# A change to a kernel

A Trainium2 kernel in raw Bass. Each change is traced through the code before it is run; then its result is given, and at the end why.

## The inputs

From the reference program:

~~~python
kernel_name = 'mk_xattn_ffn_d2_seqx_r8_2cc354'
~~~

The reference program's inputs, by name, type and shape:

~~~text
x: float32 [2, 512, 128]
ctx_1024: float32 [2, 77, 128]
L0_xattn_Wq: float32 [128, 128]
L0_xattn_bq: float32 [128]
L0_xattn_Wk: float32 [128, 128]
L0_xattn_bk: float32 [128]
L0_xattn_Wv: float32 [128, 128]
L0_xattn_bv: float32 [128]
L0_xattn_scale: float32 [1, 1, 128]
L0_ffn_Wr: float32 [8, 128]
L0_ffn_W1: float32 [8, 512, 128]
L0_ffn_W2: float32 [8, 128, 256]
L1_xattn_Wq: float32 [128, 128]
L1_xattn_Wkv: float32 [128, 256]
L1_ffn_W1: float32 [512, 128]
L1_ffn_b1: float32 [512]
L1_ffn_W2: float32 [128, 512]
L1_ffn_b2: float32 [128]
~~~

## The kernel

This version passes the check below. Parts that the changes do not touch are left out, as marked.

~~~python
import concourse.bass as bass
from concourse import mybir
from contextlib import ExitStack
import numpy as np
P = 128
B, N_TOK, C = 2, 512, 128
CTX = 77
HEADS = 16
HEAD_DIM = C // HEADS
EXPERTS, FFN = 8, 256
TILES = N_TOK // P
CHUNKS_PER_EXPERT = FFN // P
CHUNKS = EXPERTS * CHUNKS_PER_EXPERT
FF1 = 4 * C
FF1_CHUNKS = FF1 // P
# ... lines 16 to 19 left out
LN_EPS = 1e-5
# ... lines 21 to 29 left out
def build(nc, x, pack, rows, w1, w2, ternary_w, out):
# ... lines 31 to 33 left out
    with ctx:
        def sb(name, shape, dt=f32):
            return ctx.enter_context(nc.sbuf_tensor(name, shape, dt))
        def sem(name):
            return ctx.enter_context(nc.semaphore(name))
        def bank(name):
            return ctx.enter_context(nc.psum_tensor(name, [P, 512], f32))
        def per_half(name, shape, dt=f32):
            return [sb(f"{name}_{h}", shape, dt) for h in range(B)]
# ... lines 43 to 47 left out
        x_in = per_half("x_in", [P, TILES, C])
        def packed(name):
            a, b = PACK[name]
            return small[:, a:b]
        ctxT, ident = packed("ctxT"), packed("ident")
# ... lines 53 to 73 left out
        bq_inv_sp = sb("bq_inv_sp", [P, 1])
# ... lines 75 to 88 left out
        v1 = sb("v1", [CTX, B, C])
        LN = range(8)
        ln_stats = [sb(f"ln_stats_{i}", [P, TILES, 6]) for i in LN]
# ... lines 92 to 104 stand in the diff
        q_inv_eps = per_half("q_inv_eps", [P, TILES])
        den = per_half("den", [P, TILES, HEADS])
# ... lines 107 to 113 stand in the diff
        top8_at = per_half("top8_at", [P, TILES, 8], u32)
        gap = per_half("gap", [P, TILES])
        gap_tanh = per_half("gap_tanh", [P, TILES])
# ... lines 117 to 121 left out
        routeT = per_half("routeT", [2 * EXPERTS, N_TOK], f32r)
        moeT = [sb("moeT", [P, N_TOK])] * B
        x2 = per_half("x2", [P, TILES, C])
# ... lines 125 to 147 stand in the diff
        acc_ps = bank("acc_ps")
# ... lines 149 to 154 stand in the diff
        w1_in = [sem(f"w1_in_{e}") for e in range(EXPERTS)]
        w2_in = [sem(f"w2_in_{e}") for e in range(EXPERTS)]
        ones_set, powers_set, v_ones_set = sem("ones_set"), sem("powers_set"), sem("v_ones_set")
        scale_row_ps, scale_read = sem("scale_row_ps"), sem("scale_read")
# ... lines 159 to 165 left out
        k1T_ps_ready, k1T_ready = sem("k1T_ps_ready"), sem("k1T_ready")
        wqk_ps_ready, wqk_ready = sem("wqk_ps_ready"), sem("wqk_ready")
        v1_ps_ready, v1_ready = sem("v1_ps_ready"), sem("v1_ready")
# ... lines 169 to 198 stand in the diff
            sem("ff_ps_ready"), sem("gelu_ready"), sem("gelu_hi_ready"), sem("gelu_lo_ready"))
        y_ps_ready, y_ready, y_stored = sem("y_ps_ready"), sem("y_ready"), sem("y_stored")
        dve_chain, act_chain, pool_chain = sem("dve_chain"), sem("act_chain"), sem("pool_chain")
        def ln_index(layer, h, which):
            return 4 * layer + 2 * h + which
        block = ctx.enter_context(nc.Block())
        @block.sync
        def _(sp_q):
# ... lines 207 to 219 stand in the diff
                sp_q.wait_ge(y_ready, h + 1)
                sp_q.dma_start(out[:, h, :], yT[h][:, :]).then_inc(y_stored, 16)
            sp_q.wait_ge(y_stored, 16 * B)
        @block.gpsimd
        def _(pool):
            nc.gpsimd.memset(ones[:, :], 1.0).then_inc(ones_set, 1)
            nc.gpsimd.memset(half_power[:, :], 0.5).then_inc(powers_set, 1)
            nc.gpsimd.memset(neg_half_power[:, :], -0.5).then_inc(powers_set, 1)
# ... lines 228 to 236 stand in the diff
                                        ALU.pow).then_inc(k_factor_ready, 1)
            def q_root(h):
# ... lines 239 to 241 left out
            def w_lo(e):
                pool.wait_ge(w_hi_ready, 2 * e + 2)
                nc.gpsimd.tensor_tensor(w1_lo[:, e, :], w1_raw[:, e % RAW, :], w1_hi[:, e, :].bitcast(f32),
                                        ALU.subtract).then_inc(w_lo_ready, 1)
# ... lines 246 to 282 stand in the diff
                act.wait_ge(w1_in[e], 16)
                nc.scalar.activation(w1_hi[:, e, :], w1_raw[:, e % RAW, :], ACT.Copy).then_inc(w_hi_ready, 1)
                act.wait_ge(w2_in[e], 16)
                nc.scalar.activation(w2_hi[:, e, :, :], w2_raw[:, e % RAW, :, :], ACT.Copy).then_inc(w_hi_ready, 1)
# ... lines 287 to 313 left out
            def abs_sums():
                act.wait_ge(tw_in, 16)
                for i in range(2):
                    if i:
                        act.wait_ge(abs_ready, i)
# ... lines 319 to 330 stand in the diff
                nc.scalar.activation(q_sq[h][:, :], q_act[h][:, :], ACT.Square).then_inc(q_sq_ready, 1)
# ... lines 332 to 352 stand in the diff
                if n >= HL:
                    act.wait_ge(w2_done, n - HL + 1)
                nc.scalar.activation(hid_hi[n % HL][:, :], hid[n % AB][:, :], ACT.Copy).then_inc(hid_hi_ready, 1)
            def read_acc(h):
                act.wait_ge(acc_ready, h + 1)
                nc.scalar.activation(moeT[h][:, :], acc_ps[:, :], ACT.Copy).then_inc(moeT_ready, 1)
            def softmax_exp(h):
                act.wait_ge(s_shift_ready, h + 1)
                nc.scalar.activation(s_exp[h][:, :, :], s_shift[h][:, :, :], ACT.Exp,
                                     scale=float(1.0 / np.sqrt(C))).then_inc(s_exp_ready, 1)
            def read_probsT(h):
                act.wait_ge(probsT_ps_ready, h + 1)
                nc.scalar.activation(probsT[h][:, :], side1[0:CTX, :], ACT.Copy).then_inc(probsT_ready, 1)
            def ff_gelu(h, c):
                k = FF1_CHUNKS * h + c
                act.wait_ge(ff_ps_ready, k + 1)
                if h:
                    act.wait_ge(gelu_lo_ready, k - FF1_CHUNKS + 1)
# ... lines 371 to 451 stand in the diff
            links = [0]
# ... lines 453 to 456 left out
            def ln_begin(src, i):
                for t in range(TILES):
                    last = nc.vector.bn_stats(ln_stats[i][:, t, :], src[:, t, :])
                link(last)
# ... lines 461 to 473 stand in the diff
                                                    op0=ALU.max, op1=ALU.add))
# ... lines 475 to 504 left out
            def select_round():
                nc.vector.tensor_tensor(select[:, :, :],
                                        ident[0:2 * EXPERTS, 0:EXPERTS].unsqueeze(2).broadcast_to([2 * EXPERTS, EXPERTS, P]),
                                        ident[0:2 * EXPERTS, EXPERTS:2 * EXPERTS].unsqueeze(2).broadcast_to([2 * EXPERTS, EXPERTS, P]),
                                        ALU.add).then_inc(select_ready, 1)
            def q_second(h):
                dve.wait_ge(q_relu_ready, h + 1)
                nc.vector.tensor_scalar(q_act[h][:, :], q_relu[h][:, :], eps_inv_sp[:, :], None, ALU.add).then_inc(q_act_ready, 1)
            def q_third(h):
                dve.wait_ge(q_sq_ready, h + 1)
                nc.vector.tensor_tensor(q_cube[h][:, :], q_sq[h][:, :], q_act[h][:, :], ALU.mult).then_inc(q_cube_ready, 1)
            def att0_begin(h):
                dve.wait_ge(att0_ps_ready, h + 1)
                link(nc.vector.reciprocal(q_rec[h][:, :], side0[:, 0:TILES]))
                nc.vector.tensor_tensor(q_ratio[h][:, :], side0[:, TILES:2 * TILES], q_rec[h][:, :],
                                        ALU.mult).then_inc(q_ratio_ready, 1)
            def att0_end(h):
# ... lines 522 to 530 left out
                for i, ps in enumerate((side0[:, P:P + 2 * KV_COLS], side1[:, 0:2 * KV_COLS])):
                    nd = ps.rearrange("p (t c) -> p t c", t=2)[:, :, 0:C]
                    last = nc.vector.tensor_tensor(
# ... lines 534 to 536 left out
                        ALU.mult)
                last.then_inc(att0_read, 1)
                dve.wait_ge(att0_read, h + 1)
# ... lines 540 to 546 stand in the diff
                lg = side1[:, 0:TILES * EXPERTS].rearrange("p (t e) -> p t e", t=TILES)
# ... lines 548 to 554 left out
            def route_weights(h):
# ... lines 556 to 572 left out
                nc.vector.tensor_tensor(route_hl[h][:, :, EXPERTS:2 * EXPERTS], route[h][:, :, :],
                                        route_hl[h][:, :, 0:EXPERTS].bitcast(f32), ALU.subtract).then_inc(route_ready, 1)
            def route_T(h):
                dve.wait_ge(routeT_ps_ready, h + 1)
# ... lines 577 to 588 stand in the diff
                    dve.wait_ge(w2_done, n - HL + 1)
                nc.vector.tensor_tensor(hid_lo[n % HL][:, :], hid[n % AB][:, :], hid_hi[n % HL][:, :].bitcast(f32),
                                        ALU.subtract).then_inc(hid_lo_ready, 1)
# ... lines 592 to 596 left out
            def ternary(i):
# ... lines 598 to 600 left out
                nc.vector.scalar_tensor_tensor(out=tern[:, i, :], in0=tw_raw[:, i, :], scalar=t_hi[:, i:i + 1],
                                               in1=below[:, :], op0=ALU.is_gt, op1=ALU.subtract).then_inc(tern_ready, 1)
            def add_moe(h):
                dve.wait_ge(moe_ps_ready, h + 1)
                nc.vector.tensor_tensor(x2[h][:, :, :], side0[:, :].rearrange("p (t c) -> p t c", t=TILES),
                                        x1[h][:, :, :], ALU.add).then_inc(x2_ready, 1)
                dve.wait_ge(x2_ready, h + 1)
            def softmax_shift(h):
                dve.wait_ge(score_ps_ready, h + 1)
                sc = side0[:, 0:TILES * CTX].rearrange("p (t k) -> p t k", t=TILES)
# ... lines 611 to 628 stand in the diff
                                        ALU.subtract).then_inc(xn4_lo_ready, 1)
            def ff_rest(h, c):
                k = FF1_CHUNKS * h + c
                dve.wait_ge(gelu_hi_ready, k + 1)
                nc.vector.tensor_tensor(gelu_lo[c][:, :], gelu[c][:, :], gelu_hi[c][:, :].bitcast(f32),
# ... lines 634 to 713 stand in the diff
            xn4_rest(1)
            for c in range(FF1_CHUNKS):
                ff_rest(1, c)
# ... lines 717 to 726 stand in the diff
                nc.tensor.matmul(gate_ps[1][:, 0:C], ones[0:1, :], row_sb[:, 4 * C:5 * C],
# ... lines 728 to 746 left out
            def head_sums():
# ... lines 748 to 753 left out
                last.then_inc(kvh_ps_ready, 1)
# ... lines 755 to 766 stand in the diff
                pe.wait_ge(q_sq_ready, h + 1)
# ... lines 768 to 770 left out
                for t in range(TILES):
                    last = nc.tensor.matmul(side0[:, TILES + t:TILES + t + 1], q_six[h][:, t * P:(t + 1) * P], ones[:, 0:1],
# ... lines 773 to 783 stand in the diff
                pe.wait_ge(logits_read, h + 1)
# ... lines 785 to 788 left out
            def spread(g):
# ... lines 790 to 794 left out
                nc.tensor.matmul(spread_ps[:, :], select[:, e, :], routeT[h][:, :], start=True, stop=True).then_inc(spread_ready, 1)
# ... lines 796 to 821 stand in the diff
                e, c = divmod(j, CHUNKS_PER_EXPERT)
# ... lines 823 to 827 left out
                hi, lo = hid_hi[m % HL][:, :], hid_lo[m % HL][:, :]
# ... lines 829 to 831 left out
                if j == CHUNKS - 1:
                    pe.wait_ge(w2_done, m + 1)
# ... lines 834 to 840 stand in the diff
                if h == 0:
                    pe.wait_ge(tern_ready, 1)
                for t in range(TILES):
                    last = nc.tensor.transpose(side0[:, t * P:(t + 1) * P], moeT[h][:, t * P:(t + 1) * P], ident)
                last.then_inc(moe_ps_ready, 1)
            def scores(h):
                pe.wait_ge(xn3T_ready, h + 1)
                pe.wait_ge(x2_ready, h + 1)
                pe.wait_ge(wqk_ready, 1)
                for t in range(TILES):
                    last = nc.tensor.matmul(side0[:, t * CTX:(t + 1) * CTX], xn3T[h][:, t * P:(t + 1) * P],
# ... lines 852 to 860 stand in the diff
                for t in range(TILES):
                    last = nc.tensor.matmul(side0[:, t * C:(t + 1) * C], probsT[h][:, t * P:(t + 1) * P], v1[:, h, :],
# ... lines 863 to 869 stand in the diff
                    pe.wait_ge(y_ready, h)
# ... lines 871 to 873 left out
            def ff_up(h, c):
                pe.wait_ge(xn4_lo_ready, h + 1)
                pe.wait_ge(tern_ready, 2)
# ... lines 877 to 883 stand in the diff
                nc.tensor.matmul(ff_ps[c][:, :], w, xn4_lo[h][:, :], start=True, stop=False)
                nc.tensor.matmul(ff_ps[c][:, :], w, xn4_hi[h][:, :], start=False, stop=True).then_inc(ff_ps_ready, 1)
            def ff_down(h, c):
# ... lines 887 to 891 left out
                if c == FF1_CHUNKS - 1:
                    last.then_inc(y_ps_ready, 1)
# ... lines 894 to 958 stand in the diff
            for c in range(FF1_CHUNKS):
                ff_up(1, c)
            for c in range(FF1_CHUNKS):
                ff_down(1, c)
# ... lines 963 to 995 left out
~~~

## The check

Each version is built for the chip and then run in the instruction-level simulator with its race detector on. The run must end, and the outputs must be finite and agree with the reference within bounds. A version can fail by a data race, a semaphore race, a deadlock, NaN or inf, wrong values, a read of memory that it has not written, or a refusal by the build. The simulator fills memory that was never written with NaN and refuses most reads of bytes that still belong to an earlier tile.

## Change 1, to the kernel above

~~~diff
--- before.py
+++ after.py
@@ -92,13 +92,14 @@
         ln_mv = [sb(f"ln_mv_{i}", [P, TILES, 2]) for i in LN]
         ln_var = [sb(f"ln_var_{i}", [P, TILES]) for i in LN]
         ln_rstd = [sb(f"ln_rstd_{i}", [P, TILES]) for i in LN]
-        ln_out = [sb(f"ln_out_{i}", [P, TILES, C]) for i in range(2)] * 4
+        ln_out_ring = [sb(f"ln_out_{h}", [P, TILES, C]) for h in range(B)]
+        ln_out = [ln_out_ring[i // 2 % B] for i in LN]
         xn1T = per_half("xn1T", [P, N_TOK])
         q_relu = [sb("q_relu", [P, N_TOK])] * B
         q_act = [sb("q_act", [P, N_TOK])] * B
-        q_sq = [sb("q_sq", [P, N_TOK])] * B
-        q_cube = [sb("q_cube", [P, N_TOK])] * B
-        q_six = [sb("q_six", [P, N_TOK])] * B
+        q_sq = per_half("q_sq", [P, N_TOK])
+        q_cube = per_half("q_cube", [P, N_TOK])
+        q_six = per_half("q_six", [P, N_TOK])
         q_rec = per_half("q_rec", [P, TILES])
         q_ratio = per_half("q_ratio", [P, TILES])
         q_inv = per_half("q_inv", [P, TILES])
@@ -107,7 +108,6 @@
         inv_den = per_half("inv_den", [P, TILES, HEADS])
         x1 = per_half("x1", [P, TILES, C])
         att0 = x1
-        xn2T = [sb("xn2T", [P, N_TOK])] * B
         xn2_hi = per_half("xn2_hi", [P, N_TOK], f32r)
         xn2_lo = per_half("xn2_lo", [P, N_TOK], f32r)
         top8 = per_half("top8", [P, TILES, 8])
@@ -125,23 +125,22 @@
         xn3T = [sb("xn3T", [P, N_TOK])] * B
         s_max = per_half("s_max", [P, TILES])
         s_shift = [sb("s_shift", [P, TILES, CTX])] * B
-        s_exp = [sb("s_exp", [P, TILES, CTX])] * B
+        s_exp = per_half("s_exp", [P, TILES, CTX])
         s_sum = per_half("s_sum", [P, TILES])
         s_inv = per_half("s_inv", [P, TILES])
-        probs = [sb("probs", [P, TILES, CTX])] * B
         probsT = [sb("probsT", [CTX, N_TOK])] * B
-        x3 = per_half("x3", [P, TILES, C])
+        x3 = x1
         xn4_hi = per_half("xn4_hi", [P, N_TOK], f32r)
         xn4_lo = per_half("xn4_lo", [P, N_TOK], f32r)
-        yT = [q_six[0], sb("yT", [P, N_TOK])]
-        SG, SW, AB, HL = 3, 2, 2, 4
+        yT = q_six
+        SG, SW, AB, HL = 3, 3, 3, 4
         silu_g = [sb(f"silu_g_{i}", [P, N_TOK]) for i in range(SG)]
-        silu_w = [sb(f"silu_w_{i}", [P, N_TOK]) for i in range(SW)]
+        gated = [sb(f"gated_{i}", [P, N_TOK]) for i in range(SW)]
         hid = [sb(f"hid_{i}", [P, N_TOK]) for i in range(AB)]
         hid_hi = [sb(f"hid_hi_{i}", [P, N_TOK], f32r) for i in range(HL)]
         hid_lo = [sb(f"hid_lo_{i}", [P, N_TOK], f32r) for i in range(HL)]
         route_b = [sb(f"route_b_{i}", [P, N_TOK]) for i in range(2)]
-        gelu = [q_relu[0], q_act[0], q_sq[0], q_cube[0]]
+        gelu = [q_relu[0], q_act[0], q_sq[0], q_sq[1]]
         gelu_hi, gelu_lo = hid_hi, hid_lo
         gate_ps = [bank("gate_ps_0"), bank("gate_ps_1")]
         val_ps = [bank("val_ps_0"), bank("val_ps_1")]
@@ -149,6 +148,7 @@
         spread_ps = bank("spread_ps")
         side0 = bank("side0")
         side1 = bank("side1")
+        q_ps = [side1, gate_ps[1]]
         ff_ps = [gate_ps[0], gate_ps[1], val_ps[0], val_ps[1]]
         small_in, rows_in, tw_in = sem("small_in"), sem("rows_in"), sem("tw_in")
         x_loaded = [sem(f"x_loaded_{h}") for h in range(B)]
@@ -169,30 +169,28 @@
         abs_ready, abs_ps_ready, tern_ready, select_ready = (
             sem("abs_ready"), sem("abs_ps_ready"), sem("tern_ready"), sem("select_ready"))
         w_hi_ready, w_lo_ready = sem("w_hi_ready"), sem("w_lo_ready")
-        var_ready, rstd_ready, ln_ready = sem("var_ready"), sem("rstd_ready"), sem("ln_ready")
-        lnT_ps_ready = sem("lnT_ps_ready")
+        var_ready, rstd_ready, ln_ready, lnT_ps_ready = (
+            [sem(f"{name}_{i}") for i in LN] for name in ("var_ready", "rstd_ready", "ln_ready", "lnT_ps_ready"))
         xn1T_ready, q_ps_ready, q_relu_ready, q_act_ready = (
             sem("xn1T_ready"), sem("q_ps_ready"), sem("q_relu_ready"), sem("q_act_ready"))
         q_sq_ready, q_cube_ready, q_six_ready = (
             sem("q_sq_ready"), sem("q_cube_ready"), sem("q_six_ready"))
         att0_ps_ready, q_ratio_ready, q_inv_ready, att0_read = (
             sem("att0_ps_ready"), sem("q_ratio_ready"), sem("q_inv_ready"), sem("att0_read"))
-        xn2T_ready, xn2_hi_ready, xn2_lo_ready = (
-            sem("xn2T_ready"), sem("xn2_hi_ready"), sem("xn2_lo_ready"))
+        xn2_hi_ready, xn2_lo_ready = sem("xn2_hi_ready"), sem("xn2_lo_ready")
         logits_ready, logits_read, gap_ready, gap_tanh_ready = (
             sem("logits_ready"), sem("logits_read"), sem("gap_ready"), sem("gap_tanh_ready"))
         route_ready, routeT_ps_ready, routeT_ready = (
             sem("route_ready"), sem("routeT_ps_ready"), sem("routeT_ready"))
         spread_ready, route_b_ready = sem("spread_ready"), sem("route_b_ready")
         gate_ready, val_ready = sem("gate_ready"), sem("val_ready")
-        silu_ready, silu_w_ready, hid_ready = sem("silu_ready"), sem("silu_w_ready"), sem("hid_ready")
+        silu_ready, gated_ready, hid_ready = sem("silu_ready"), sem("gated_ready"), sem("hid_ready")
         hid_hi_ready, hid_lo_ready, w2_done = sem("hid_hi_ready"), sem("hid_lo_ready"), sem("w2_done")
         acc_ready, moeT_ready, moe_ps_ready, x2_ready = (
             sem("acc_ready"), sem("moeT_ready"), sem("moe_ps_ready"), sem("x2_ready"))
         xn3T_ready, score_ps_ready, s_shift_ready, s_exp_ready = (
             sem("xn3T_ready"), sem("score_ps_ready"), sem("s_shift_ready"), sem("s_exp_ready"))
-        probs_ready, probsT_ps_ready, probsT_ready = (
-            sem("probs_ready"), sem("probsT_ps_ready"), sem("probsT_ready"))
+        probsT_ps_ready, probsT_ready = sem("probsT_ps_ready"), sem("probsT_ready")
         att1_ps_ready, x3_ready = sem("att1_ps_ready"), sem("x3_ready")
         xn4_hi_ready, xn4_lo_ready = sem("xn4_hi_ready"), sem("xn4_lo_ready")
         ff_ps_ready, gelu_ready, gelu_hi_ready, gelu_lo_ready = (
@@ -207,13 +205,12 @@
             sp_q.dma_start(x_in[0][:, :, :], x[0].rearrange("(p t) c -> p t c", t=TILES)).then_inc(x_loaded[0], 16)
             sp_q.dma_start(row_sb[:, :], rows).then_inc(rows_in, 16)
             sp_q.dma_start(small[:, :], pack).then_inc(small_in, 16)
+            sp_q.dma_start(x_in[1][:, :, :], x[1].rearrange("(p t) c -> p t c", t=TILES)).then_inc(x_loaded[1], 16)
             for e in range(EXPERTS):
                 if e >= RAW:
                     sp_q.wait_ge(w_lo_ready, 2 * (e - RAW) + 2)
                 sp_q.dma_start(w1_raw[:, e % RAW, :], w1[:, e, :]).then_inc(w1_in[e], 16)
                 sp_q.dma_start(w2_raw[:, e % RAW, :, :], w2[:, e, :, :]).then_inc(w2_in[e], 16)
-                if e == 1:
-                    sp_q.dma_start(x_in[1][:, :, :], x[1].rearrange("(p t) c -> p t c", t=TILES)).then_inc(x_loaded[1], 16)
                 if e == RAW - 1:
                     sp_q.dma_start(tw_raw[:, :, :], ternary_w).then_inc(tw_in, 16)
             for h in range(B):
@@ -228,9 +225,9 @@
             nc.gpsimd.memset(v_ones[:, :, C:KV_COLS], 1.0).then_inc(v_ones_set, 1)
             pool.wait_ge(powers_set, 2)
             def rstd(i):
-                pool.wait_ge(var_ready, i + 1)
+                pool.wait_ge(var_ready[i], 1)
                 nc.gpsimd.tensor_tensor(ln_rstd[i][:, :], ln_var[i][:, :], neg_half_power[:, 0:TILES],
-                                        ALU.pow).then_inc(rstd_ready, 1)
+                                        ALU.pow).then_inc(rstd_ready[i], 1)
             def k_root():
                 pool.wait_ge(k_ratio_ready, 1)
                 nc.gpsimd.tensor_tensor(k_factor[:, :], k_ratio[:, :], half_power[0:CTX, 0:B],
@@ -246,37 +243,46 @@
                 nc.gpsimd.tensor_tensor(w2_lo[:, e, :, :], w2_raw[:, e % RAW, :, :], w2_hi[:, e, :, :].bitcast(f32),
                                         ALU.subtract).then_inc(w_lo_ready, 1)
             def weigh(n):
-                pool.wait_ge(silu_ready, n + 1)
+                pool.wait_ge(gated_ready, n + 1)
                 pool.wait_ge(route_b_ready, n // CHUNKS_PER_EXPERT + 1)
-                if n >= SW:
-                    pool.wait_ge(hid_ready, n - SW + 1)
-                nc.gpsimd.tensor_tensor(silu_w[n % SW][:, :], silu_g[n % SG][:, :],
+                if n >= AB:
+                    pool.wait_ge(hid_lo_ready, n - AB + 1)
+                nc.gpsimd.tensor_tensor(hid[n % AB][:, :], gated[n % SW][:, :],
                                         route_b[(n // CHUNKS_PER_EXPERT) % 2][:, :],
-                                        ALU.mult).then_inc(silu_w_ready, 1)
+                                        ALU.mult).then_inc(hid_ready, 1)
+            def ff_round(h, c):
+                k = FF1_CHUNKS * h + c
+                pool.wait_ge(gelu_ready, k + 1)
+                if h:
+                    pool.wait_ge(y_ps_ready, h)
+                else:
+                    pool.wait_ge(w2_done, B * CHUNKS - HL + c + 1)
+                nc.gpsimd.tensor_scalar(gelu_hi[c][:, :], gelu[c][:, :], 1.0, 0.0, ALU.mult, ALU.add).then_inc(gelu_hi_ready, 1)
             rstd(ln_index(0, 0, 0))
             k_root()
+            rstd(ln_index(0, 1, 0))
             w_lo(0)
             q_root(0)
             w_lo(1)
             rstd(ln_index(0, 0, 1))
             w_lo(2)
-            w_lo(3)
             for n in range(B * CHUNKS):
                 weigh(n)
-                if n == 0:
-                    rstd(ln_index(0, 1, 0))
-                if n in (1, 3, 5, 7):
-                    w_lo(4 + n // 2)
-                if n == 7:
+                if n % 2 == 0 and n < 10:
+                    w_lo(3 + n // 2)
+                if n == 1:
                     q_root(1)
-                if n == 9:
+                if n == 4:
                     rstd(ln_index(0, 1, 1))
-                if n == 21:
+                if n == 20:
                     rstd(ln_index(1, 0, 0))
-                if n == 28:
-                    rstd(ln_index(1, 0, 1))
+            rstd(ln_index(1, 0, 1))
             rstd(ln_index(1, 1, 0))
+            for c in range(FF1_CHUNKS):
+                ff_round(0, c)
             rstd(ln_index(1, 1, 1))
+            for c in range(FF1_CHUNKS):
+                ff_round(1, c)
         @block.scalar
         def _(act):
             def w_hi(e):
@@ -319,12 +325,12 @@
                     nc.scalar.activation(below[:, :], tw_raw[:, i, :], ACT.Abs,
                                          accum_out=abs_sum[:, i:i + 1]).then_inc(abs_ready, 1)
             def copy_T(dst, src, i, done):
-                act.wait_ge(lnT_ps_ready, i + 1)
+                act.wait_ge(lnT_ps_ready[i], 1)
                 nc.scalar.activation(dst[:, :], src[:, :], ACT.Copy).then_inc(done, 1)
             def q_first(h):
                 act.wait_ge(q_ps_ready, h + 1)
                 act.wait_ge(sp_ready, 1)
-                nc.scalar.activation(q_relu[h][:, :], side1[:, :], ACT.Relu, bias=bq_inv_sp[:, :],
+                nc.scalar.activation(q_relu[h][:, :], q_ps[h][:, :], ACT.Relu, bias=bq_inv_sp[:, :],
                                      scale=inv_sp[:, C:C + 1]).then_inc(q_relu_ready, 1)
             def q_square(h):
                 act.wait_ge(q_act_ready, h + 1)
@@ -332,21 +338,18 @@
             def q_sixth(h):
                 act.wait_ge(q_cube_ready, h + 1)
                 nc.scalar.activation(q_six[h][:, :], q_cube[h][:, :], ACT.Square).then_inc(q_six_ready, 1)
-            def xn2_round(h):
-                act.wait_ge(xn2T_ready, h + 1)
-                nc.scalar.activation(xn2_hi[h][:, :], xn2T[h][:, :], ACT.Copy).then_inc(xn2_hi_ready, 1)
             def route_tanh(h):
                 act.wait_ge(gap_ready, h + 1)
                 nc.scalar.activation(gap_tanh[h][:, :], gap[h][:, :], ACT.Tanh, scale=0.5).then_inc(gap_tanh_ready, 1)
             def silu(n):
                 act.wait_ge(gate_ready, n + 1)
                 if n >= SG:
-                    act.wait_ge(silu_w_ready, n - SG + 1)
+                    act.wait_ge(gated_ready, n - SG + 1)
                 nc.scalar.activation(silu_g[n % SG][:, :], gate_ps[n % 2][:, :], ACT.Silu).then_inc(silu_ready, 1)
             def read_spread(g):
                 act.wait_ge(spread_ready, g + 1)
                 if g >= 2:
-                    act.wait_ge(silu_w_ready, CHUNKS_PER_EXPERT * (g - 1))
+                    act.wait_ge(hid_ready, CHUNKS_PER_EXPERT * (g - 1))
                 nc.scalar.activation(route_b[g % 2][:, :], spread_ps[:, :], ACT.Copy).then_inc(route_b_ready, 1)
             def hid_round(n):
                 act.wait_ge(hid_ready, n + 1)
@@ -371,81 +374,68 @@
                 a, _b = PACK["b1"]
                 nc.scalar.activation(gelu[c][:, :], ff_ps[c][:, :], ACT.Gelu,
                                      bias=small[:, a + c:a + c + 1]).then_inc(gelu_ready, 1)
-            def ff_round(h, c):
-                k = FF1_CHUNKS * h + c
-                act.wait_ge(gelu_ready, k + 1)
-                if h:
-                    act.wait_ge(y_ps_ready, h)
-                else:
-                    act.wait_ge(w2_done, B * CHUNKS - HL + c + 1)
-                nc.scalar.activation(gelu_hi[c][:, :], gelu[c][:, :], ACT.Copy).then_inc(gelu_hi_ready, 1)
             def finish(h):
                 act.wait_ge(y_ps_ready, h + 1)
                 a, b = PACK["b2"]
                 nc.scalar.activation(yT[h][:, :], spread_ps[:, :], ACT.Identity, bias=small[:, a:b]).then_inc(y_ready, 1)
+            nc.scalar.preload_act_table_set("natural_log_exp_and_others")
             softplus()
             copy_T(xn1T[0], side0, ln_index(0, 0, 0), xn1T_ready)
             k_squares(k_div, k_sq, k_div_ready, 0, k_sq_ready)
+            q_first(0)
+            q_square(0)
             k_squares(k_cube, k_six, k_cube_ready, 1, k_six_ready)
-            q_first(0)
             w_hi(0)
-            q_square(0)
             q_sixth(0)
+            copy_T(xn1T[1], spread_ps, ln_index(0, 1, 0), xn1T_ready)
             ctx1_reads()
             w_hi(1)
+            w_hi(2)
+            q_first(1)
+            q_square(1)
+            q_sixth(1)
             wqk_read()
-            w_hi(2)
-            copy_T(xn2T[0], side0, ln_index(0, 0, 1), xn2T_ready)
-            xn2_round(0)
-            route_tanh(0)
-            w_hi(3)
+            copy_T(xn2_hi[0], side0, ln_index(0, 0, 1), xn2_hi_ready)
             for n in range(B * CHUNKS):
                 silu(n)
-                if n % CHUNKS_PER_EXPERT == 0:
+                if n == 0:
+                    route_tanh(0)
+                    w_hi(3)
+                if n % CHUNKS_PER_EXPERT == 0 and n:
                     read_spread(n // CHUNKS_PER_EXPERT)
-                if n in (0, 1, 2, 3):
-                    w_hi(4 + n)
-                if n >= 1:
-                    hid_round(n - 1)
-                if n == 3:
-                    copy_T(xn1T[1], side0, ln_index(0, 1, 0), xn1T_ready)
-                if n == 4:
-                    q_first(1)
-                if n == 5:
-                    q_square(1)
-                if n == 6:
-                    q_sixth(1)
+                if n == 1:
+                    read_spread(0)
+                if n in (2, 4, 6, 8):
+                    w_hi(3 + n // 2)
+                if n >= 2:
+                    hid_round(n - 2)
+                if n == 7:
+                    copy_T(xn2_hi[1], side0, ln_index(0, 1, 1), xn2_hi_ready)
+                if n == 9:
+                    route_tanh(1)
                 if n == 11:
-                    copy_T(xn2T[1], side0, ln_index(0, 1, 1), xn2T_ready)
-                    xn2_round(1)
-                if n == 12:
-                    route_tanh(1)
-                if n == 14:
                     abs_sums()
                 if n == 19:
                     read_acc(0)
-                if n == 23:
+                if n == 24:
                     copy_T(xn3T[0], side1, ln_index(1, 0, 0), xn3T_ready)
-                if n == 25:
+                if n == 27:
                     softmax_exp(0)
-                if n == 26:
+                if n == 29:
                     read_probsT(0)
-                if n == 30:
-                    copy_T(xn4_hi[0], side0, ln_index(1, 0, 1), xn4_hi_ready)
+            hid_round(B * CHUNKS - 2)
             hid_round(B * CHUNKS - 1)
+            read_acc(1)
+            copy_T(xn4_hi[0], side0, ln_index(1, 0, 1), xn4_hi_ready)
+            copy_T(xn3T[1], side1, ln_index(1, 1, 0), xn3T_ready)
+            softmax_exp(1)
             for c in range(FF1_CHUNKS):
                 ff_gelu(0, c)
-            read_acc(1)
-            for c in range(FF1_CHUNKS):
-                ff_round(0, c)
-            copy_T(xn3T[1], side1, ln_index(1, 1, 0), xn3T_ready)
+            read_probsT(1)
             finish(0)
-            softmax_exp(1)
-            read_probsT(1)
             copy_T(xn4_hi[1], side0, ln_index(1, 1, 1), xn4_hi_ready)
             for c in range(FF1_CHUNKS):
                 ff_gelu(1, c)
-                ff_round(1, c)
             finish(1)
         @block.vector
         def _(dve):
@@ -461,13 +451,12 @@
                 for t in range(TILES):
                     last = nc.vector.bn_aggr(ln_mv[i][:, t, :], ln_stats[i][:, t, :])
                 link(last)
-                nc.vector.tensor_scalar(ln_var[i][:, :], ln_mv[i][:, :, 1], LN_EPS, None, ALU.add).then_inc(var_ready, 1)
+                nc.vector.tensor_scalar(ln_var[i][:, :], ln_mv[i][:, :, 1], LN_EPS, None, ALU.add).then_inc(var_ready[i], 1)
             def ln_end(src, i):
-                dve.wait_ge(rstd_ready, i + 1)
-                for t in range(TILES):
-                    last = nc.vector.tensor_scalar(ln_out[i][:, t, :], src[:, t, :], ln_mv[i][:, t, 0:1],
-                                                   ln_rstd[i][:, t:t + 1], ALU.subtract, ALU.mult)
-                last.then_inc(ln_ready, 1)
+                dve.wait_ge(rstd_ready[i], 1)
+                for t in range(TILES):
+                    nc.vector.tensor_scalar(ln_out[i][:, t, :], src[:, t, :], ln_mv[i][:, t, 0:1],
+                                            ln_rstd[i][:, t:t + 1], ALU.subtract, ALU.mult).then_inc(ln_ready[i], 1)
             def softplus_end():
                 dve.wait_ge(sp_ln_ready, 1)
                 link(nc.vector.scalar_tensor_tensor(out=sp[:, :], in0=sp_in[:, :], scalar=0.0, in1=sp_ln[:, :],
@@ -540,7 +529,7 @@
                 link(nc.vector.tensor_tensor(x1[h][:, :, :], x_in[h][:, :, :], att0[h][:, :, :], ALU.add))
             def xn2_rest(h):
                 dve.wait_ge(xn2_hi_ready, h + 1)
-                nc.vector.tensor_tensor(xn2_lo[h][:, :], xn2T[h][:, :], xn2_hi[h][:, :].bitcast(f32),
+                nc.vector.tensor_tensor(xn2_lo[h][:, :], side0[:, :], xn2_hi[h][:, :].bitcast(f32),
                                         ALU.subtract).then_inc(xn2_lo_ready, 1)
             def route_top(h):
                 dve.wait_ge(logits_ready, h + 1)
@@ -577,12 +566,11 @@
                 nc.vector.tensor_copy(routeT[h][:, :], side1[0:2 * EXPERTS, :]).then_inc(routeT_ready, 1)
             def hidden(n):
                 dve.wait_ge(val_ready, n + 1)
-                dve.wait_ge(silu_w_ready, n + 1)
-                if n >= AB:
-                    dve.wait_ge(hid_hi_ready, n - AB + 1)
-                    dve.wait_ge(hid_lo_ready, n - AB + 1)
-                nc.vector.tensor_tensor(hid[n % AB][:, :], val_ps[n % 2][:, :], silu_w[n % SW][:, :],
-                                        ALU.mult).then_inc(hid_ready, 1)
+                dve.wait_ge(silu_ready, n + 1)
+                if n >= SW:
+                    dve.wait_ge(hid_ready, n - SW + 1)
+                nc.vector.tensor_tensor(gated[n % SW][:, :], val_ps[n % 2][:, :], silu_g[n % SG][:, :],
+                                        ALU.mult).then_inc(gated_ready, 1)
             def hidden_rest(n):
                 dve.wait_ge(hid_hi_ready, n + 1)
                 if n >= HL:
@@ -611,18 +599,17 @@
                 link(nc.vector.tensor_reduce(s_max[h][:, :], sc, AX.X, ALU.max))
                 nc.vector.tensor_tensor(s_shift[h][:, :, :], sc, s_max[h][:, :].unsqueeze(2).broadcast_to([P, TILES, CTX]),
                                         ALU.subtract).then_inc(s_shift_ready, 1)
-            def softmax_end(h):
+            def softmax_sum(h):
                 dve.wait_ge(s_exp_ready, h + 1)
                 link(nc.vector.tensor_reduce(s_sum[h][:, :], s_exp[h][:, :, :], AX.X, ALU.add))
                 link(nc.vector.reciprocal(s_inv[h][:, :], s_sum[h][:, :]))
-                nc.vector.tensor_tensor(probs[h][:, :, :], s_exp[h][:, :, :],
-                                        s_inv[h][:, :].unsqueeze(2).broadcast_to([P, TILES, CTX]),
-                                        ALU.mult).then_inc(probs_ready, 1)
             def add_att1(h):
                 dve.wait_ge(att1_ps_ready, h + 1)
-                nc.vector.tensor_tensor(x3[h][:, :, :], side0[:, :].rearrange("p (t c) -> p t c", t=TILES),
-                                        x2[h][:, :, :], ALU.add).then_inc(x3_ready, 1)
-                dve.wait_ge(x3_ready, h + 1)
+                for t in range(TILES):
+                    nc.vector.scalar_tensor_tensor(out=x3[h][:, t, :], in0=side0[:, t * P:(t + 1) * P],
+                                                   scalar=s_inv[h][:, t:t + 1], in1=x2[h][:, t, :],
+                                                   op0=ALU.mult, op1=ALU.add).then_inc(x3_ready, 1)
+                dve.wait_ge(x3_ready, TILES * (h + 1))
             def xn4_rest(h):
                 dve.wait_ge(xn4_hi_ready, h + 1)
                 nc.vector.tensor_tensor(xn4_lo[h][:, :], side0[:, :], xn4_hi[h][:, :].bitcast(f32),
@@ -634,80 +621,81 @@
                                         ALU.subtract).then_inc(gelu_lo_ready, 1)
             dve.wait_ge(x_loaded[0], 16)
             ln_begin(x_in[0], ln_index(0, 0, 0))
+            ln_end(x_in[0], ln_index(0, 0, 0))
             dve.wait_ge(small_in, 16)
-            ln_end(x_in[0], ln_index(0, 0, 0))
             softplus_end()
             keys_first()
+            dve.wait_ge(x_loaded[1], 16)
             keys_cube()
+            q_second(0)
+            ln_begin(x_in[1], ln_index(0, 1, 0))
+            q_third(0)
             keys_ratio()
-            q_second(0)
             keys_end()
-            q_third(0)
+            ln_end(x_in[1], ln_index(0, 1, 0))
             kv_mask()
-            select_round()
+            q_second(1)
             att0_begin(0)
+            q_third(1)
             att0_end(0)
             ln_begin(x1[0], ln_index(0, 0, 1))
+            select_round()
             ln_end(x1[0], ln_index(0, 0, 1))
-            dve.wait_ge(x_loaded[1], 16)
-            ln_begin(x_in[1], ln_index(0, 1, 0))
             xn2_rest(0)
-            route_top(0)
-            route_weights(0)
-            route_T(0)
             for n in range(B * CHUNKS):
                 hidden(n)
-                if n >= 1:
-                    hidden_rest(n - 1)
+                if n == 0:
+                    route_top(0)
                 if n == 1:
-                    ln_end(x_in[1], ln_index(0, 1, 0))
+                    route_weights(0)
+                    route_T(0)
+                if n >= 2:
+                    hidden_rest(n - 2)
+                if n == 3:
+                    att0_begin(1)
                 if n == 4:
-                    q_second(1)
-                if n == 5:
-                    q_third(1)
-                if n == 7:
-                    att0_begin(1)
-                if n == 8:
                     att0_end(1)
                     ln_begin(x1[1], ln_index(0, 1, 1))
+                if n == 5:
+                    ln_end(x1[1], ln_index(0, 1, 1))
+                if n == 8:
+                    xn2_rest(1)
+                if n == 9:
+                    route_top(1)
                 if n == 10:
-                    ln_end(x1[1], ln_index(0, 1, 1))
+                    route_weights(1)
                 if n == 12:
-                    xn2_rest(1)
-                    route_top(1)
+                    route_T(1)
                 if n == 13:
-                    route_weights(1)
-                if n == 14:
-                    route_T(1)
-                if n == 16:
                     thresholds()
                     ternary(0)
-                if n == 17:
+                if n == 14:
                     ternary(1)
                 if n == 20:
                     add_moe(0)
                     ln_begin(x2[0], ln_index(1, 0, 0))
-                if n == 22:
+                if n == 21:
                     ln_end(x2[0], ln_index(1, 0, 0))
-                if n == 24:
+                if n == 26:
                     softmax_shift(0)
-                if n == 25:
-                    softmax_end(0)
-                if n == 27:
+                if n == 28:
+                    softmax_sum(0)
+                if n == 31:
                     add_att1(0)
                     ln_begin(x3[0], ln_index(1, 0, 1))
-                if n == 29:
-                    ln_end(x3[0], ln_index(1, 0, 1))
-                if n == 30:
-                    xn4_rest(0)
+            hidden_rest(B * CHUNKS - 2)
             hidden_rest(B * CHUNKS - 1)
+            ln_end(x3[0], ln_index(1, 0, 1))
             add_moe(1)
             ln_begin(x2[1], ln_index(1, 1, 0))
+            xn4_rest(0)
             ln_end(x2[1], ln_index(1, 1, 0))
-            for c in range(FF1_CHUNKS):
+            softmax_shift(1)
+            for c in range(2):
                 ff_rest(0, c)
-            softmax_shift(1)
-            softmax_end(1)
+            softmax_sum(1)
+            for c in range(2, FF1_CHUNKS):
+                ff_rest(0, c)
             add_att1(1)
             ln_begin(x3[1], ln_index(1, 1, 1))
             ln_end(x3[1], ln_index(1, 1, 1))
@@ -717,10 +705,10 @@
         @block.tensor
         def _(pe):
             def ln_T(dst, i):
-                pe.wait_ge(ln_ready, i + 1)
-                for t in range(TILES):
+                for t in range(TILES):
+                    pe.wait_ge(ln_ready[i], t + 1)
                     last = nc.tensor.transpose(dst[:, t * P:(t + 1) * P], ln_out[i][:, t, :], ident)
-                last.then_inc(lnT_ps_ready, 1)
+                last.then_inc(lnT_ps_ready[i], 1)
             def bias_rows():
                 pe.wait_ge(ones_set, 1)
                 pe.wait_ge(rows_in, 16)
@@ -755,12 +743,18 @@
             def q_project(h):
                 pe.wait_ge(xn1T_ready, h + 1)
                 if h:
-                    pe.wait_ge(routeT_ready, h)
-                nc.tensor.matmul(side1[:, :], packed("Wq0"), xn1T[h][:, :], start=True, stop=True).then_inc(q_ps_ready, 1)
+                    pe.wait_ge(scale_read, 1)
+                    pe.wait_ge(act_chain, 1)
+                nc.tensor.matmul(q_ps[h][:, :], packed("Wq0"), xn1T[h][:, :], start=True, stop=True).then_inc(q_ps_ready, 1)
             def att0_products(h):
                 pe.wait_ge(kvh_ready, 1)
                 pe.wait_ge(q_cube_ready, h + 1)
-                pe.wait_ge(q_relu_ready, h + 1)
+                if h:
+                    pe.wait_ge(routeT_ready, h)
+                    pe.wait_ge(xn2_lo_ready, h)
+                else:
+                    pe.wait_ge(q_relu_ready, 1)
+                    pe.wait_ge(xn1T_ready, 1)
                 for t in range(TILES):
                     ps = side0[:, P + t * KV_COLS:P + (t + 1) * KV_COLS] if t < 2 else side1[:, (t - 2) * KV_COLS:(t - 1) * KV_COLS]
                     nc.tensor.matmul(ps, q_cube[h][:, t * P:(t + 1) * P], kv_heads[:, h, :], start=True, stop=True)
@@ -773,11 +767,13 @@
                                             start=True, stop=True)
                 last.then_inc(att0_ps_ready, 1)
             def router(h):
-                pe.wait_ge(xn2T_ready, h + 1)
+                pe.wait_ge(xn2_lo_ready, h + 1)
                 pe.wait_ge(att0_read, h + 1)
                 for t in range(TILES):
-                    last = nc.tensor.matmul(side1[:, t * EXPERTS:(t + 1) * EXPERTS], xn2T[h][:, t * P:(t + 1) * P],
-                                            packed("WrT"), start=True, stop=True)
+                    for part in (xn2_lo, xn2_hi):
+                        last = nc.tensor.matmul(side1[:, t * EXPERTS:(t + 1) * EXPERTS],
+                                                part[h][:, t * P:(t + 1) * P].bitcast(f32), packed("WrT"),
+                                                start=(part is xn2_lo), stop=(part is xn2_hi))
                 last.then_inc(logits_ready, 1)
             def route_turn(h):
                 pe.wait_ge(route_ready, h + 1)
@@ -796,26 +792,26 @@
             def up(ps, h, e, col, done):
                 hi, lo = w1_hi[:, e, col:col + P], w1_lo[:, e, col:col + P]
                 nc.tensor.matmul(ps, lo, xn2_hi[h][:, :], start=True, stop=False)
-                nc.tensor.matmul(ps, hi, xn2_lo[h][:, :], start=False, stop=False)
-                nc.tensor.matmul(ps, hi, xn2_hi[h][:, :], start=False, stop=True).then_inc(done, 1)
+                nc.tensor.matmul(ps, hi, xn2_hi[h][:, :], start=False, stop=False)
+                pe.wait_ge(xn2_lo_ready, h + 1)
+                nc.tensor.matmul(ps, hi, xn2_lo[h][:, :], start=False, stop=True).then_inc(done, 1)
             def chunk_up(n):
                 h, j = divmod(n, CHUNKS)
                 e, c = divmod(j, CHUNKS_PER_EXPERT)
-                pe.wait_ge(xn2_lo_ready, h + 1)
+                pe.wait_ge(xn2_hi_ready, h + 1)
                 if h == 0:
                     pe.wait_ge(w_lo_ready, 2 * e + 2)
                 if n == 0:
                     pe.wait_ge(kv_read, 1)
                     pe.wait_ge(wqk_ready, 1)
                 if n == 1:
-                    pe.wait_ge(scale_read, 1)
-                    pe.wait_ge(act_chain, 1)
+                    pe.wait_ge(q_relu_ready, 2)
                     pe.wait_ge(v1_ready, 1)
                 if n >= 2:
                     pe.wait_ge(silu_ready, n - 1)
                 up(gate_ps[n % 2][:, :], h, e, FFN + c * P, gate_ready)
                 if n >= 2:
-                    pe.wait_ge(hid_ready, n - 1)
+                    pe.wait_ge(gated_ready, n - 1)
                 up(val_ps[n % 2][:, :], h, e, c * P, val_ready)
             def chunk_down(m):
                 h, j = divmod(m, CHUNKS)
@@ -834,7 +830,7 @@
                     pe.sem_inc(acc_ready, 1)
             def ternary_sum():
                 pe.wait_ge(abs_ready, 2)
-                pe.wait_ge(xn2T_ready, B)
+                pe.wait_ge(xn2_lo_ready, B)
                 nc.tensor.matmul(side0[:, 0:2], ones[:, :], abs_sum[:, :], start=True, stop=True).then_inc(abs_ps_ready, 1)
             def moe_turn(h):
                 pe.wait_ge(moeT_ready, h + 1)
@@ -852,9 +848,9 @@
                                             wq_k1T[:, h * CTX:(h + 1) * CTX], start=True, stop=True)
                 last.then_inc(score_ps_ready, 1)
             def probs_turn(h):
-                pe.wait_ge(probs_ready, h + 1)
-                for t in range(TILES):
-                    last = nc.tensor.transpose(side1[0:CTX, t * P:(t + 1) * P], probs[h][:, t, :], ident)
+                pe.wait_ge(s_exp_ready, h + 1)
+                for t in range(TILES):
+                    last = nc.tensor.transpose(side1[0:CTX, t * P:(t + 1) * P], s_exp[h][:, t, :], ident)
                 last.then_inc(probsT_ps_ready, 1)
             def att1_products(h):
                 pe.wait_ge(probsT_ready, h + 1)
@@ -863,7 +859,7 @@
                                             start=True, stop=True)
                 last.then_inc(att1_ps_ready, 1)
             def residual_T(h):
-                pe.wait_ge(x3_ready, h + 1)
+                pe.wait_ge(x3_ready, TILES * (h + 1))
                 if h == 0:
                     pe.wait_ge(route_b_ready, B * EXPERTS)
                 else:
@@ -877,7 +873,7 @@
                 if h == 0:
                     pe.wait_ge(silu_ready, B * CHUNKS)
                     if c >= 2:
-                        pe.wait_ge(hid_ready, B * CHUNKS)
+                        pe.wait_ge(gated_ready, B * CHUNKS)
                 else:
                     pe.wait_ge(gelu_ready, c + 1)
                 w = tern[:, 0, c * P:(c + 1) * P]
@@ -894,65 +890,62 @@
             bias_rows()
             ctx0_keys_values()
             ln_T(side0, ln_index(0, 0, 0))
+            q_project(0)
             ctx1_keys_values()
-            q_project(0)
+            ln_T(spread_ps, ln_index(0, 1, 0))
+            head_sums()
+            q_project(1)
             ctx1_wq_keys()
-            head_sums()
-            pe.wait_ge(xn1T_ready, 1)
             att0_products(0)
             pe.wait_ge(att0_read, 1)
             ln_T(side0, ln_index(0, 0, 1))
-            router(0)
-            route_turn(0)
             for n in range(B * CHUNKS):
-                if n % CHUNKS_PER_EXPERT == 0:
-                    spread(n // CHUNKS_PER_EXPERT)
                 chunk_up(n)
+                if n == 0:
+                    router(0)
+                if n == 1:
+                    route_turn(0)
+                    spread(0)
+                if n % CHUNKS_PER_EXPERT == 1 and n + 1 < B * CHUNKS:
+                    spread(n // CHUNKS_PER_EXPERT + 1)
                 if n >= W2_LAG:
                     chunk_down(n - W2_LAG)
                 if n == 2:
-                    pe.wait_ge(xn2T_ready, 1)
-                    ln_T(side0, ln_index(0, 1, 0))
-                if n == 3:
-                    q_project(1)
-                if n == 7:
                     att0_products(1)
-                if n == 10:
+                if n == 6:
                     pe.wait_ge(att0_read, 2)
                     ln_T(side0, ln_index(0, 1, 1))
+                if n == 8:
+                    router(1)
                 if n == 11:
-                    router(1)
-                if n == 13:
                     route_turn(1)
-                if n == 15:
+                if n == 12:
                     ternary_sum()
                 if n == 19:
                     moe_turn(0)
-                if n == 22:
+                if n == 23:
                     pe.wait_ge(routeT_ready, 2)
                     ln_T(side1, ln_index(1, 0, 0))
-                if n == 23:
+                if n == 25:
                     scores(0)
-                if n == 25:
+                if n == 28:
                     probs_turn(0)
-                if n == 26:
+                if n == 30:
                     att1_products(0)
-                if n == 29:
-                    ln_T(side0, ln_index(1, 0, 1))
-            residual_T(0)
-            ff_up(0, 0)
-            ff_up(0, 1)
             for m in range(B * CHUNKS - W2_LAG, B * CHUNKS):
                 chunk_down(m)
-            ff_up(0, 2)
-            ff_up(0, 3)
+            residual_T(0)
+            pe.wait_ge(x3_ready, TILES)
+            ln_T(side0, ln_index(1, 0, 1))
             pe.wait_ge(xn4_lo_ready, 1)
             moe_turn(1)
             for c in range(FF1_CHUNKS):
-                ff_down(0, c)
+                ff_up(0, c)
             ln_T(side1, ln_index(1, 1, 0))
             scores(1)
             probs_turn(1)
+            for c in range(FF1_CHUNKS):
+                ff_down(0, c)
             att1_products(1)
             residual_T(1)
             ln_T(side0, ln_index(1, 1, 1))
~~~

### Trace

**Step 1, the diff by hunk.**
- `ln_out` becomes a two-buffer ring indexed `i // 2 % B`. `q_sq`, `q_cube`, `q_six` and `s_exp` become per half.
- `xn2T` and `probs` go. `x3 = x1`, `yT = q_six`, `silu_w` becomes `gated`, SW = AB = 3, and `gelu[3]` is `q_sq[1]`.
- `q_ps = [side1, gate_ps[1]]`.
- Semaphores: `var_ready`, `rstd_ready`, `ln_ready` and `lnT_ps_ready` are now one per index; `gated_ready` is new.
- SP: the load of `x_in[1]` moves earlier.
- Pool: `weigh` now makes `hid`, `ff_round` arrives, and the order changes.
- ACT: `xn2_round` and `ff_round` go, `copy_T` goes straight to `xn2_hi`, and the order changes.
- DVE: `hidden` makes `gated`, `softmax_sum` replaces `softmax_end`, `add_att1` scales by `s_inv`, and the order changes.
- PE: `ln_T` waits per tile, `router` sums two parts, `up` waits late for lo, and the prologue, loop and tail are reordered.

**Step 2, the ring of `ln_out`.** With i = 4·layer + 2h + which, `i // 2 % 2` equals h. Indices 0, 1, 4, 5 use buffer 0 and indices 2, 3, 6, 7 use buffer 1. Could index 1 overwrite index 0 before PE has read it? `att0_begin(0)` waits for `att0_ps_ready`; PE reaches `att0_products(0)` only after `xn1T_ready` 1, so the transposes of index 0 are done. The same chain covers 2 then 3.

**Step 3, q buffers.** `q_relu` and `q_act` stay single. `q_first(1)` follows `q_square(0)` on ACT, which waited for `q_act_ready` 1, so `q_second(0)` has read `q_relu`. `q_second(1)` overwrites `q_act` after `q_third(0)`, which waited for `q_sq_ready` 1. Its ACT reader is done.

**Step 4, prologue order.** DVE `ln_end(x_in[1])` needs `rstd_ready[2]`; Pool gives it after `k_root`, whose input comes from `keys_ratio`, earlier on DVE. ACT `q_sixth(1)` needs `q_third(1)`, which follows `att0_begin(0)`. That needs PE `att0_products(0)`, behind `ctx1_wq_keys`, while `ctx1_reads` is already issued on ACT. No printed wait closes a loop here. The banks used by `ctx1_keys_values` and `head_sums` are left out, so whether `spread_ps` or `gate_ps[1]` is free for `ln_T(spread_ps, 2)` and `q_project(1)` cannot be read. `q_project(1)` does wait for `scale_read` and `act_chain`.

**Step 5, rings of the expert loop.**
- `silu(3)` waits for `gated_ready` 1, so `silu_g[0]` is free.
- `hidden(3)` waits for `hid_ready` 1, so `gated[0]` is free.
- `weigh(3)` waits for `hid_lo_ready` 1. `hidden_rest(0)` had itself waited for `hid_hi_ready` 1, so both readers of `hid[0]` are done.
- `read_spread(2)` waits for `hid_ready` 2, so chunks 0 and 1 have left `route_b[0]`.
- `chunk_up(2)` waits for `silu_ready` 1 and `gated_ready` 1, so both banks 0 are read.

**Step 6, loop progress.** Pool at n=1 stops in `q_root(1)` until DVE `att0_begin(1)` at n=3. Does DVE n=3 need Pool's n=2? `hidden(3)` needs `hid_ready` 1, and `hidden_rest(1)` needs `hid_hi_ready` 2, hence `hid_ready` 2, already given by `weigh(1)`. PE n=2 issues `att0_products(1)` with `routeT_ready` 1 from DVE n=1. It moves on.
At n=1, `route_turn(0)` needs `route_weights(0)`, which follows `hidden(1)`; `chunk_up(1)` stands before `route_turn(0)`. Fine.
In the middle, `ln_T(side0, 3)` at n=6, the ACT copy at 7, `xn2_rest(1)` and `router(1)` at 8, `route_top(1)` at 9, `route_weights(1)` at 10, `route_turn(1)` at 11 and `route_T(1)` at 12 each follow their producers. `W2_LAG` is left out; `hidden_rest(n - 2)` requires at least 2.

**Step 7, router operands.** For each t, `xn2_lo` starts and `xn2_hi` stops in side1. Groups run one after another, so a later start clears bits only of closed groups, as the Trainium skill's PSUM page describes. Both operands are read as f32, which is legal.

**Step 8, attention of half 0.** `scores(0)` at PE 25, shift at 26, exp at 27, `probs_turn(0)` at 28, read at 29, `att1_products(0)` at 30, `add_att1(0)` at DVE 31. The factor `s_inv` may be applied after the product, since it is per row. `add_att1` has only one PSUM tensor input. `x3_ready` reaches 4, matching `TILES * (h + 1)`. Writing `x3[0]` over `x1[0]` is safe: `add_moe(0)` waited for `x2_ready`.

**Step 9, the tail, each queue in order.**
PE: the last `chunk_down`s, `residual_T(0)`, `ln_T(side0, 5)`, then `pe.wait_ge(xn4_lo_ready, 1)`, then `moe_turn(1)`.
DVE: `hidden_rest(30)`, `hidden_rest(31)`, `ln_end(x3[0], 5)`, `add_moe(1)`, `ln_begin(x2[1], 6)`, then `xn4_rest(0)`.
Who raises `xn4_lo_ready`? Only `xn4_rest`, by `ALU.subtract).then_inc(xn4_lo_ready, 1)`, and its first call stands behind `add_moe(1)` on DVE. What does `add_moe(1)` wait for? `dve.wait_ge(moe_ps_ready, h + 1)`, value 2. Who raises `moe_ps_ready`? Only `moe_turn`, by `last.then_inc(moe_ps_ready, 1)`; `moe_turn(0)` gave 1. The second increment stands behind PE's wait for `xn4_lo_ready` 1.
So PE waits for `xn4_rest(0)`, queued behind DVE's wait, and DVE waits for `moe_turn(1)`, queued behind PE's wait. In the old order `xn4_rest(0)` ran at DVE n == 30, ahead of `add_moe(1)`; that call was removed there and put after it.

**Step 10, can something break the cycle?** A wait blocks its own queue, and each engine has its own instruction stream. Neither semaphore has another printed producer, and the left-out lines in the DVE tail come after `xn4_rest(1)`. The cycle holds on every schedule. ACT then stops too: `copy_T(xn3T[1])` needs `lnT_ps_ready[6]`, which PE never reaches.

**Step 11, weighing.** The certain fault is the cycle between `xn4_lo_ready` and `moe_ps_ready` after the expert loop. The rivals that would be met earlier are the unseen bank assignments in the prologue and the unseen `W2_LAG`, which the printed lines do not show to be wrong. The forecast is a hang once the last expert chunks are done.

Verdict before the run: it deadlocks (chance of passing: 2 in 100).

### Result

The version deadlocked.

~~~text
DeadlockException: Deadlock detected!
simulate(): machine quiescent with 29 timeline(s) still parked — deadlock:
  core 0 I-1123: parked on SemWait { wait: SyncWait { sync_type: semaphore, id: 215, ant_name: Some("moe_ps_ready"), wait_mode: sem_ge_imm, wait_value: Some(2), wait_reg: None }, receive_overhead_ns: 7 }
  core 0 I-1935: parked on SemWait { wait: SyncWait { sync_type: semaphore, id: 226, ant_name: Some("xn4_lo_ready"), wait_mode: sem_ge_imm, wait_value: Some(1), wait_reg: None }, receive_overhead_ns: 12 }
[cut]
~~~

## Trying a fix

Step 9 found it: the message's `moe_ps_ready` wait for 2 is DVE's `add_moe(1)`, and its `xn4_lo_ready` wait for 1 is PE's before `moe_turn(1)`. That PE wait protects `side0`, so `xn4_rest(0)` must move ahead of `add_moe(1)`.

~~~diff
--- before.py
+++ after.py
@@ -687,7 +687,7 @@
             hidden_rest(B * CHUNKS - 1)
             ln_end(x3[0], ln_index(1, 0, 1))
+            xn4_rest(0)
             add_moe(1)
             ln_begin(x2[1], ln_index(1, 1, 0))
-            xn4_rest(0)
             ln_end(x2[1], ln_index(1, 1, 0))
             softmax_shift(1)
~~~

`xn4_rest(0)` needs only the ACT copy of `ln_T(side0, 5)`, whose source `ln_end(x3[0], 5)` still stands before it on DVE. ACT's earlier `read_acc(1)` needs only the last expert chunks. PE then passes its wait and `moe_turn(1)` frees `add_moe(1)`. Counts and space are unchanged. The printed tail shows no further cycle; the remaining risk is a race or value fault in the reordered prologue or tail that the hang hid. Chance of passing: 84 in 100.

The patched version passed the check.

The pass confirms that moving `xn4_rest(0)` ahead of `add_moe(1)` removes the hang, and it showed no second fault behind it; the patched version was not run on a chip. The patch cures the fault and adds no needless order: with PE's `side0` wait kept, `moe_turn(1)`, and so `add_moe(1)`, had to follow `xn4_rest(0)` anyway. It gives up no part of the change that could have run.

## Why change 1 failed

The deciding rule comes from the code and the Trainium skill's architecture page: each engine runs its own instruction stream, and the engines meet only through semaphores. A wait therefore holds back everything behind it on its own queue, including an increment that another engine needs first.

In the passing kernel `xn4_rest(0)` ran at `n == 30`, ahead of `add_moe(1)`, which protected these lines. The skill's hang page lists an unsatisfiable set of waits as a cause of hangs, so a chip would hang too (not run).

The trace in hindsight. The forecast was right, and step 9 decided it: it took both queue orders from the code. One slip stands in step 10: "the left-out lines in the DVE tail come after `xn4_rest(1)`". No DVE tail line is left out: after `xn4_rest(1)` stand only the printed `ff_rest(1, c)` calls. The verdict is unaffected. Steps 4 and 6 left open the prologue banks and `W2_LAG`. The deadlock put both engines past the expert loop, so neither blocked progress up to there. The patched version leaves both as they were and passed, so the check found no race on those banks either.

To carry over. When calls are reordered on one engine's queue, list for each moved call the semaphore it raises and check that no wait now in front of it needs, through any chain of engines, that very increment. Check likewise the calls that now stand behind the moved call's own waits.
